# A change to a kernel

A Trainium2 kernel in raw Bass for eight cores. Each change is traced through the code before it is run; then its result is given, and at the end why.

## The inputs

The reference program's inputs, by name, type and shape, before any split over the cores:

~~~text
x: float32 [2, 256, 512]
ctx_4096: float32 [2, 512, 512]
L0_xattn_x1_scale: float32 [1]
L0_xattn_x1_zp: float32 [1]
L0_xattn_x2_scale: float32 [1]
L0_xattn_x2_zp: float32 [1]
L0_ffn_gate_w: float32 [1376, 512]
L0_ffn_up_w: float32 [1376, 512]
L0_ffn_down_w: float32 [512, 1376]
L0_ffn_gate_scale: float32 []
L0_ffn_up_scale: float32 []
L0_ffn_down_scale: float32 []
L1_xattn_Wq: float32 [512, 4096]
L1_xattn_Wk: float32 [512, 512]
L1_xattn_Wv: float32 [512, 512]
L1_xattn_Wo: float32 [4096, 512]
L1_ffn_gate_w: float32 [512, 8]
L1_ffn_expert_w: float32 [8, 512, 512]
L2_xattn_Wq: float32 [512, 4096]
L2_xattn_Wk: float32 [512, 1024]
L2_xattn_Wv: float32 [512, 1024]
L2_xattn_Wo: float32 [4096, 512]
L2_xattn_q_norm_w: float32 [128]
L2_xattn_k_norm_w: float32 [128]
L2_ffn_w1: int32 [5504, 64]
L2_ffn_s1: float32 [11008]
L2_ffn_w2: int32 [5504, 64]
L2_ffn_s2: float32 [11008]
L2_ffn_w3: int32 [5504, 64]
L2_ffn_s3: float32 [11008]
L3_xattn_Wq: float32 [512, 512]
L3_xattn_bq: float32 [512]
L3_xattn_Wk: float32 [512, 512]
L3_xattn_bk: float32 [512]
L3_ffn_router_weight: float32 [64, 512]
L3_ffn_router_bias: float32 [64]
L3_ffn_expert_bias: float32 [64, 512]
~~~

## The kernel

This version passes the check below. Parts that the changes do not touch are left out, as marked.

~~~python
from collections import Counter
from contextlib import ExitStack
import concourse.bass as bass
from concourse import mybir
F32 = mybir.dt.float32
F32R = mybir.dt.float32r
BF16 = mybir.dt.bfloat16
I32 = mybir.dt.int32
ALU = mybir.AluOpType
ACT = mybir.ActivationFunctionType
AX = mybir.AxisListType
CORES = 8
P = 128
B, SQ, D = 2, 256, 512
SC = 512
QUARTERS = CORES // B
OWN = SQ // QUARTERS
KT = D // P
TT = SQ // P
CT = SC // P
KV = SC + SQ
KVT = KV // P
HD = 128
HEADS = 32
KV_HEADS = {2: 4, 4: 8}
GROUPS = 8
PAIR = 2
INTER = 1376
IT = -(-INTER // P)
EXPERTS = 8
ROUTED = 64
GROUP = 64
HALF = GROUP // 2
HT = 12
ROUND = 1.5 * 2.0 ** 23
MID = 128.0
BIG = 3.0e38
MSB = (4, None, ALU.arith_shift_right)
LSB = (28, 28, ALU.logical_shift_left, ALU.arith_shift_right)
def tiles_of(block):
    return TT if block <= 4 else 1
def nibble_of(kind, column):
    return int((kind * HALF + column * INTER) % (2 * GROUP) >= GROUP)
def classes(kind, nibble):
    r = [x for x in range(4) if nibble_of(kind, x) == nibble]
    return slice(r[0], r[1] + 1, r[1] - r[0])
CHUNKS = [("w1", 0), ("w3", 0), ("w1", 1), ("w3", 1), ("w1", 2), ("w3", 2), *[("w2", k) for k in range(4)]]
BUFFERS = 3
SLOT = 2048
POOL_SHARE = {"w_gu": 0.75, "w_dn": 0, "w_o4": 0.5, "w_xk": 1}
def parts_of(n):
    return 3 if CHUNKS[n][0] == "w2" else 2
def scaled(n):
    return [("DM", n, i) for i in range(parts_of(n))]
def chunk_width(n):
    return 3 * D if CHUNKS[n][0] == "w2" else SLOT
def slot_of(load):
    return load[0]
def array_of(load):
    return load[1]
def width_of(load):
    return {"w_dn": D, "w_gu": SLOT // 2}.get(array_of(load), SLOT)
def piece(step):
    _, load, i, n = step
    size = width_of(load) // n
    share = POOL_SHARE.get(array_of(load), 0.625)
    return i * size, i * size + int(size * share), i * size + size
def lo_parts(step):
    lo, mid, hi = piece(step)
    return int(mid > lo) + int(mid < hi)
def split(load, n=1):
    return [(k, load, i, n) for i in range(n) for k in ("HI", "LO")]
def loaded(slot, array, row):
    load = (slot, array, row)
    return [("W", load), *split(load)]
def adds(step):
    k = step[0]
    if k == "W":
        return {"dma_" + slot_of(step[1]): 16}
    if k == "PK":
        return {f"dma_pk{step[1] % BUFFERS}": 16}
    if k == "SC":
        return {f"dma_scale{step[1] % 2}": 16}
    if k == "DS":
        return {"nib": 1}
    if k == "DM":
        return {"dq": 1}
    if k == "HI":
        return {"hi_" + slot_of(step[1]): 1}
    if k == "LO":
        return {"lo_" + slot_of(step[1]): lo_parts(step)}
    if k == "K":
        return {"g_full": 1, "g_done": 1, "hi": 1}
    if k == "KN":
        return {"g_full": 1, "g_done": 1, "k_sq": 1, "k_ln": 1, "k_r": 1}
    if k == "QT":
        return {"g_full": 1, "g_done": 1, "hi": 1, "q_sq": 1}
    if k == "QN":
        return {"g_full": 1, "g_done": 1, "q_ln": 1, "rq": 1}
    if k in ("V", "PV", "q"):
        return {"g_full": 1, "g_done": 1, "hi": 1}
    if k in ("Wo", "E", "gate", "qmm", "ck", "cq", "cpv", "rl", "rm", "fold4"):
        return {"g_full": 1, "g_done": 1}
    if k == "xnT":
        return {"t_full": 1, "t_done": 1, "hi": 1}
    if k in ("xqT", "xT", "ct", "rt"):
        return {"t_full": 1, "t_done": 1}
    if k == "S":
        return {"s_full": 1, "s_max": 1, "bias": 1}
    if k == "X":
        return {"exp": 1}
    if k == "R":
        return {"rinv": 1, "p_ready": 1}
    if k in ("T", "KT"):
        return {"t_full": 2, "t_done": 2, "hi": 2}
    if k == "GU":
        return {"g_full": 1, "g_done": 1, "silu": 1, "hi": 1, "inner": 1}
    if k == "GT":
        return {"i_full": 1, "silu": 1, "i_done": 1}
    if k == "D":
        return {"y_full": TT} if step[1] == IT - 1 else {"d_full": 1}
    if k == "D2":
        return {"d_full": 1}
    if k == "bn":
        return {"var": 1, "rstd": 1}
    if k == "xn":
        return {"xn": 1}
    return {}
class Counts:
    def __init__(self):
        self.value = Counter(g_done=2, t_done=2)
    def at(self, sem, more=0):
        return self.value[sem] + more
    def any(self, sem, more=0):
        return self.value[sem] + more > 0
    def even(self, sem, more=0):
        return (self.value[sem] + more) % 2
    def passed(self, step):
        self.value.update(adds(step))
def followed(block, jobs):
    out = []
    for tt in range(tiles_of(block)):
        out += [*jobs[tt], ("bn", block, tt)]
    return out + [("xn", block, tt) for tt in range(tiles_of(block))]
def turned(block):
    return [("xnT", tt) for tt in range(tiles_of(block))]
def start_steps():
    return [("start",), *followed(0, [[]] * TT), ("scale",), *[("xqT", tt) for tt in range(TT)], ("quantise",),
            *loaded("A", "w_gu", 0), ("sums",), *followed(1, [[("qmm", tt)] for tt in range(TT)]),
            ("W", ("dn0", "w_dn", 0)), ("W", ("B", "w_gu", 1))]
def ffn_steps():
    def gu(i):
        return [*loaded("AB"[i % 2], "w_gu", i)] if i < IT else []
    def dn(i):
        return [*loaded(f"dn{i % 2}", "w_dn", i)] if i < IT else []
    out = [("begin",), *turned(1), *split(("dn0", "w_dn", 0)), *split(("B", "w_gu", 1)), ("context",), ("GU", 0), *gu(2), *dn(1), ("W", ("C", "w_k2", 0))]
    beside = [*[[("lows", kt)] for kt in range(KT)], *[split(("C", "w_k2", 0), 4)[2 * i:2 * i + 2] for i in range(4)], [("gate_split",)]]
    for i in range(IT - 1):
        out += [("GU", i + 1), *gu(i + 3)]
        out += beside.pop(0) if beside else []
        if i + 1 == IT - 2:
            out += [*loaded("B", "w_v2", 0)]
        if i + 1 == IT - 1:
            out += [*loaded("A", "w_q2", 0)]
        out += [("D", i), *dn(i + 2)]
    return out + [("V", 0, 0), ("D", IT - 1), *followed(2, [[("Yadd", tt)] for tt in range(TT)])]
def attention1_steps():
    units = 8 * GROUPS
    per_kv = units // KV_HEADS[2]
    def brought(load, n):
        parts = split(load, n)
        return [[("W", load), *parts[0:2]], *[parts[i:i + 2] for i in range(2, 2 * n, 2)]]
    out = [("begin",), ("V", 1, 0), ("V", 2, 0), *turned(2), ("V", 3, 0), ("K", 0, 0), *[("V", m, 0) for m in range(CT, KVT)],
           *loaded("B", "w_o2", 0), ("K", 0, 1), ("q", 0, 0), ("q", 0, 1),
           ("S", 0), ("S", 1), ("X", 0), ("R", 0), ("X", 1), ("R", 1), ("K", 1, 0)]
    pieces = brought(("A", "w_q2", 1), 2)
    for u in range(units - 2):
        j, r = divmod(u, 8)
        more = j + 1 < GROUPS
        out += [("S", u + 2), ("T", u), ("X", u + 2)]
        if r == 0 and j:
            out += [("PV", 2 * j - 1)]
        if r == 1 and j:
            out += [("Wo", 2)]
        if r == 2 and j:
            out += [("Wo", 3)]
        if r == 3 and more:
            out += [("q", j + 1, 0)]
        if u % per_kv in (per_kv - 6, per_kv - 4) and per_kv < u < units - per_kv:
            out += [("K", u // per_kv + 1, (u % per_kv - per_kv + 6) // 2)]
        if u == 0:
            out += [("K", 1, 1)]
        if r == 5:
            out += [("PV", 2 * j)]
        if r == 6:
            out += [*([("q", j + 1, 1)] if more else []), ("Wo", 0)]
        if r == 7:
            out += [("Wo", 1)]
        if r == 2 and j:
            pieces = brought(("B", "w_o2", j), 4)
        if r == 6 and j + 2 < GROUPS:
            pieces = brought(("A", "w_q2", j + 2), 4)
        if r == 6 and j + 2 == GROUPS:
            pieces = brought(("A", "w_ex", 0), 4)
        out += [*(pieces.pop(0) if pieces else []), ("R", u + 2)]
    return out + [("W", ("B", "w_ex", 1)), ("W", ("A", "w_ex", 2)), ("T", units - 2), ("Wo", 0), ("T", units - 1), ("Wo", 1), ("PV", 2 * GROUPS - 1),
                  *followed(3, [[("Wo", 2)], [("Wo", 3)]])]
def experts_steps():
    loads = [("AB"[e % 2], "w_ex", e) for e in range(EXPERTS)] + [("A", "w_v4", 0)]
    keys = ("C", "w_k4", 0)
    out = [("begin",), *turned(3), *[("gate", tt) for tt in range(TT)], *split(loads[1])]
    for e in range(EXPERTS - 1):
        out += [("W", loads[n]) for n in (e + 3,) if n < len(loads)]
        out += [("E", e, tt) for tt in range(TT)] + split(loads[e + 2])
        out += [*([("W", keys)] if e == 0 else []), *(split(keys, 4)[2 * e - 2:2 * e] if e else [])]
    return out + followed(4, [[("E", EXPERTS - 1, tt)] for tt in range(TT)])
def attention2_steps():
    n_kv = KV_HEADS[4]
    half = n_kv // 2
    def queries(g):
        return ("B" if g == 0 else "A" if g % 2 else "Q", "w_q4", g)
    def of_queries(g):
        return [("W", queries(g))] if g < n_kv else []
    last_output = ("A", "w_o4", n_kv - 1)
    def of_output(g):
        return split(("B", "w_o4", g), 2) if g + 1 < n_kv else []
    def weights(slot, array, g):
        return [("W", (slot, array, g))] if g < n_kv else []
    def of(k, g):
        return [(k, g)] if g < n_kv else []
    def fill(g):
        if g >= half:
            return []
        return [("KN", m, 1) for m in range(2 * g + 2, 2 * g + 4)] if g < 2 else [("V", m, 1) for m in range(3 * g - 6, 3 * g - 3)]
    def scores(g):
        return [[[(k, u)] if g < n_kv else [] for k in "SXR"] for u in (2 * g, 2 * g + 1)]
    second_k = ("C", "w_k4", 1)
    (s0, x0, r0), (s1, x1, r1) = scores(0)
    out = [("begin",), ("KN", 0, 0), ("W", queries(0)), ("KN", 1, 0), *turned(4),
           ("KN", 2, 0), ("KN", 3, 0), *[("V", m, 0) for m in range(CT)], *[("KN", m, 0) for m in range(CT, KVT)],
           ("W", queries(1)), ("W", second_k), ("KT", 0), ("V", CT, 0), *split(second_k, 2), ("W", ("C", "w_v4", 1)), ("QT", 0), ("W", ("B", "w_o4", 0)),
           ("V", CT + 1, 0), ("W", queries(2)),
           ("QN", 0), *s0, *s1, *x0, *r0, *x1, *r1,
           ("KN", 0, 1), ("KT", 1), ("KN", 1, 1), ("QT", 1), ("W", queries(3))]
    second = split(("C", "w_v4", 1), 2)
    for g in range(n_kv):
        (s0, x0, r0), (s1, x1, r1) = scores(g + 1)
        extra = {half - 1: [[("PK", 0), ("SC", 0)], [("PK", 1)]],
                 half: [[("DS", 0)], [("SC", 1), ("PK", 2)]],
                 half + 1: [[("W", last_output), ("DS", 1), ("PK", 3)], []],
                 half + 2: [[("DS", 2), ("PK", 4)], []],
                 half + 3: [[("DS", 3), ("PK", 5)], []]}.get(g, [[], []])
        b = of_output(g)
        mid = {half + 1: [*scaled(0), ("SC", 2)], half + 2: [*scaled(1), ("SC", 3)], half + 3: split(last_output, 2)}.get(g, [])
        after = [*scaled(2), ("SC", 4)] if g == half + 3 else []
        out += [("T", 2 * g), *of("QN", g + 1), *s0, ("T", 2 * g + 1), *s1, *x0, *x1, *r0, *r1, *mid,
                *([("Wo", g - 1)] if g else []), *after, *of("KT", g + 2), *of("QT", g + 2), *of_queries(g + 4),
                *(second[2:] if g == 2 else []), *b[0:1], ("PV", g), *b[1:2],
                *extra[0], *fill(g), *b[2:], *(weights("B", "w_o4", g + 1) if g + 2 < n_kv else []), *(second[0:2] if g == 1 else []), *extra[1]]
    return out + [("Wo", n_kv - 1), *followed(5, [[("fold4",)]])]
def ffn2_steps():
    keys, queries, rows = ("B", "w_xk", 0), ("Q", "w_xq", 0), ("C", "ctx_rows", 0)
    def dequantised(n):
        return [("DS", n), *scaled(n)]
    out = [("begin",), ("W", keys), ("W", queries), *scaled(3), ("SC", 5), ("PK", 6), ("xT", 5), *split(keys, 2),
           *dequantised(4), ("SC", 6), ("PK", 7), *dequantised(5), ("SC", 7), ("PK", 8), ("GT", 0),
           *dequantised(6), ("SC", 8), ("PK", 9), *dequantised(7), ("SC", 9), ("GT", 1), ("W", rows),
           *dequantised(8), *dequantised(9), ("GT", 2), ("ck", 0), *[("D2", kind) for kind in range(4)]]
    return out + followed(6, [[("fold",)]]) + [("ck", 1), ("ck", 2)]
def cross_steps():
    return [("begin",), ("xT", 6), ("ck", 3), ("cq",), ("cs",), ("ct",), *followed(7, [[("cpv",)]])]
def router_steps():
    return [("begin",), ("xT", 7), ("rl",), ("choose",), ("rx",), ("rt",), ("rm",)]
def blocks_of_steps(blocks):
    return [start_steps(), ffn_steps(), attention1_steps(), experts_steps(), attention2_steps(), ffn2_steps(),
            cross_steps(), router_steps()][:blocks]
def build_program(nc, ins, out, blocks=8):
    ctx = ExitStack()
    with ctx:
        sems = {}
        def sem(name):
            if name not in sems:
                sems[name] = ctx.enter_context(nc.semaphore(name))
            return sems[name]
        def sb(scope, name, shape, dt=F32):
            return scope.enter_context(nc.sbuf_tensor(name, shape, dt))
        def pair(scope, name, shape):
            return (sb(scope, name + "_hi", shape, F32R), sb(scope, name + "_lo", shape, F32R))
        X = sb(ctx, "X", [P, TT, D])
        H = pair(ctx, "H", [P, KT, KV])
        raw = {s: sb(ctx, "raw_" + s, [P, SLOT]) for s in "AB"}
        w = {"B": pair(ctx, "w_B", [P, SLOT])}
        ident = sb(ctx, "ident", [P, P])
        both = sb(ctx, "both", [P, P])
        ones = sb(ctx, "ones", [P, 2])
        ones_bf = sb(ctx, "ones_bf", [P, P], BF16)
        neg_half = sb(ctx, "neg_half", [P, 8])
        small = sb(ctx, "small", [P, 7])
        moments = sb(ctx, "moments", [P, TT, 6])
        mean_var = sb(ctx, "mean_var", [P, TT, 2])
        var = sb(ctx, "var", [P, TT])
        rstd = sb(ctx, "rstd", [P, TT])
        qk_w = sb(ctx, "qk_w", [P, 3])
        eps = sb(ctx, "eps", [P, 1])
        gate_raw = sb(ctx, "gate_raw", [P, KT, EXPERTS])
        gate_w = pair(ctx, "gate_w", [P, KT, EXPERTS])
        top = sb(ctx, "top", [P, 4])
        nbias = sb(ctx, "nbias", [P, 4])
        rsum = sb(ctx, "rsum", [P, 4])
        rinv = sb(ctx, "rinv", [P, 4])
        with ExitStack() as scope:
            for s in "AC":
                w[s] = pair(scope, "w_" + s, [P, SLOT])
        with ExitStack() as scope:
            raw["Q"] = sb(scope, "raw_Q", [P, SLOT])
            dq4 = sb(scope, "dq4", [P, SLOT])
            dq1 = sb(scope, "dq1", [P, SLOT])
            dq2 = sb(scope, "dq2", [P, SLOT])
        with ExitStack() as scope:
            sb(scope, "under_ffn1", [P, 4 * SLOT])
            raw["C"] = sb(scope, "raw_C", [P, SLOT])
            xn = sb(scope, "xn", [P, TT, D])
            ctx_raw = sb(scope, "ctx_raw", [P, CT, D])
            ctxT_raw = sb(scope, "ctxT_raw", [P, KT, SC])
            ctx_q = sb(scope, "ctx_q", [P, CT, D], BF16)
            xq_T = sb(scope, "xq_T", [P, KT, TT * P], BF16)
            derived = sb(scope, "derived", [P, 8])
            cz = sb(scope, "cz", [P, D])
            row_bias = sb(scope, "row_bias", [P, TT])
            q_tmp = sb(scope, "q_tmp", [P, D])
            inner = [pair(scope, f"inner{i}", [P, TT * P]) for i in range(2)]
            gated = sb(scope, "gated", [P, TT * P])
            silu = sb(scope, "silu", [P, TT * P])
            for i in range(2):
                raw[f"dn{i}"] = sb(scope, f"raw_dn{i}", [P, D])
                w[f"dn{i}"] = pair(scope, f"w_dn{i}", [P, D])
        with ExitStack() as scope:
            sb(scope, "under_attention1", [P, 4 * SLOT])
            OX = pair(scope, "OX", [P, 2, PAIR * SQ])
            PT = [pair(scope, f"PT{i}", [P, KVT, PAIR * SQ]) for i in range(2)]
            VX = pair(scope, "VX", [P, KVT, D])
            KX = [pair(scope, f"KX{i}", [P, KV]) for i in range(2)]
            QX = pair(scope, "QX", [P, 2, PAIR * SQ])
            prob = [sb(scope, f"prob{i}", [P, KV]) for i in range(2)]
        with ExitStack() as scope:
            sb(scope, "under_experts", [P, 5 * SLOT + TT * D])
            WIDE = EXPERTS + 6
            padded = sb(scope, "padded", [P, TT, WIDE])
            top8 = sb(scope, "top8", [P, TT, 8])
            left = sb(scope, "left", [P, TT, WIDE])
            chosen = sb(scope, "chosen", [P, TT, EXPERTS])
            ntop = sb(scope, "ntop", [P, TT])
            e_exp = sb(scope, "e_exp", [P, TT, EXPERTS])
            e_sum = sb(scope, "e_sum", [P, TT])
            e_inv = sb(scope, "e_inv", [P, TT])
            e_w = sb(scope, "e_w", [P, TT, EXPERTS])
        OWN4 = 4 * OWN
        with ExitStack() as scope:
            sb(scope, "under_attention2", [P, 5 * SLOT])
            XO = sb(scope, "XO", [P, KT, OWN])
            sb(scope, "beside_XO", [P, KT, OWN])
            PT4 = pair(scope, "PT4", [P, KVT, OWN4])
            VX4_0 = pair(scope, "VX4_0", [P, KVT, D])
            k_nat = [sb(scope, f"k_nat{i}", [P, KVT, 4, HD]) for i in range(2)]
            VX4 = [VX4_0, pair(scope, "VX4_1", [P, KVT, D])]
            KX4 = pair(scope, "KX4", [P, KV])
            OX4 = sb(scope, "OX4", [P, 4, 2 * OWN], F32R)
            QX4 = pair(scope, "QX4", [P, OWN4])
            prob4 = [sb(scope, f"prob4{i}", [P, KV]) for i in range(2)]
            k_ss = [sb(scope, f"k_ss{i}", [P, 4]) for i in range(2)]
            k_r = [sb(scope, f"k_r{i}", [P, 4]) for i in range(2)]
            q_sq = sb(scope, "q_sq", [P, OWN4])
            qvar = sb(scope, "qvar", [P, 2])
            rq = [sb(scope, f"rq{i}", [P, 2]) for i in range(2)]
        with ExitStack() as scope:
            sb(scope, "under_ffn2", [P, 5 * SLOT + TT * D - D])
            dq6 = sb(scope, "dq6", [P, 3 * D])
            dq7 = sb(scope, "dq7", [P, 3 * D])
            pk = [sb(scope, f"pk{i}", [P, 3 * D], I32) for i in range(BUFFERS)]
            scales = [sb(scope, f"scale{i}", [P, SLOT]) for i in range(2)]
            dq3 = sb(scope, "dq3", [P, SLOT])
            dq9 = sb(scope, "dq9", [P, 3 * D])
            KC = sb(scope, "KC", [P, KT, SC])
            dq5 = sb(scope, "dq5", [P, SLOT])
            inT = sb(scope, "inT", [P, HT, 2 * OWN])
            XP = sb(scope, "XP", [P, KT, OWN])
            silu2 = [sb(scope, f"silu2{i}", [P, 4, OWN]) for i in range(2)]
            XC = sb(scope, "XC", [P, KT, OWN])
            QC = sb(scope, "QC", [P, KT, P])
            bias_c = sb(scope, "bias_c", [P, 2, KT])
            stat_c = sb(scope, "stat_c", [P, 4])
            prob_c = sb(scope, "prob_c", [P, SC])
            PC = sb(scope, "PC", [P, CT * P])
            XR = sb(scope, "XR", [P, KT * P])
            r_raw = sb(scope, "r_raw", [P, KT, ROUTED])
            r_bias = sb(scope, "r_bias", [P, ROUTED])
            eb_raw = sb(scope, "eb_raw", [ROUTED, D])
            r_log = sb(scope, "r_log", [P, ROUTED])
            r_exp = sb(scope, "r_exp", [P, ROUTED])
            r_sc = sb(scope, "r_sc", [P, ROUTED])
            r_left = sb(scope, "r_left", [P, ROUTED])
            r_dense = sb(scope, "r_dense", [P, ROUTED])
            r_top = sb(scope, "r_top", [P, 8])
            r_stat = sb(scope, "r_stat", [P, 5])
            r_T = sb(scope, "r_T", [ROUTED, P])
            dq = [raw["C"], dq1, dq2, dq3, dq4, dq5, dq6, dq7, raw["A"], dq9]
        acc4 = X[:, 1, :]
        banks = ctx.enter_context(nc.psum_tensor("banks", [P, 8, 512], F32))
        flat = banks[:, :, :].rearrange("p b n -> p (b n)")
        S = [flat[:, 1024 * i:1024 * i + KV] for i in range(2)]
        Y = [banks[:, i, :] for i in range(4)]
        T = [banks[:, 4 + i, :] for i in range(2)]
        G = [banks[:, 6 + i, :] for i in range(2)]
        GU2 = [[Y[2], Y[3]], [Y[0], Y[1]]]
        SPAN = {0: (0, SC), 1: (SC, KV)}
        def latents(h, kt, tt):
            return h[:, kt, SC + tt * P:SC + tt * P + P]
        def latents_all(h, tt):
            return h[:, :, SC + tt * P:SC + tt * P + P]
        def f32(ap):
            return ap.bitcast(F32)
        def hi_half(stacked):
            return stacked[:, :, 0:OWN]
        def lo_half(stacked):
            return stacked[:, :, OWN:2 * OWN]
        def both_halves(ap):
            return ap.rearrange("p k (s n) -> p k s n", s=2)
        def two_copies(ap):
            return ap.unsqueeze(1).to_broadcast([P, 2, OWN])
        def twice(ap):
            return ap.unsqueeze(2).to_broadcast([P, ap.shape[1], 2, OWN])
        small_names = {n: i for i, n in enumerate(("s1", "z1", "s2", "z2", "gate", "up", "down"))}
        def sc(name):
            i = small_names[name]
            return small[:, i:i + 1]
        def probs(block, u):
            return (prob if block == 2 else prob4)[u % 2]
        def turned_probs(block, u, part, half):
            if block == 2:
                return PT[u // 4 % 2][part][:, 3 * half:3 * half + 3, (u % 4) * P:(u % 4) * P + P]
            return PT4[part][:, 3 * half:3 * half + 3, (u % 2) * P:(u % 2) * P + P]
        def values(block, m, chunk, part):
            return (VX if block <= 2 else VX4[chunk])[part][:, m, :]
        def pairs_of(bank):
            return bank.rearrange("p (t w n) -> p t w n", w=2, n=OWN)
        def walk(c, do):
            for block, steps in enumerate(blocks_of_steps(blocks)):
                for s in steps:
                    do(s, block)
                    c.passed(s)
        block = ctx.enter_context(nc.Block())
        @block.sync
        def _(sp):
            c = Counts()
            def do(step, block):
                k = step[0]
                if k == "start":
                    sp.dma_start(small[:, :], ins["small"]).then_inc(sem("dma_small"), 16)
                    sp.dma_start(X[:, :, :], ins["x"].rearrange("(t p) d -> p t d", p=P)).then_inc(sem("dma_x"), 16)
# ... lines 460 to 464 left out
                elif k == "W":
# ... lines 466 to 473 left out
                    sp.dma_start(raw[slot][:, 0:n], ins[dram][i]).then_inc(sem("dma_" + slot), 16)
                elif k in ("PK", "SC"):
                    n = step[1]
                    which, ch = CHUNKS[n]
                    if n < (BUFFERS if k == "PK" else 2):
                        sp.wait_ge(sem("g_full"), c.at("g_full"))
                        sp.wait_ge(sem("t_full"), c.at("t_full"))
                    elif k == "PK":
                        sp.wait_ge(sem("nib"), c.at("nib"))
                    else:
                        sp.wait_ge(sem("dq"), c.at("dq"))
                    if k == "PK":
                        m = 3 * D if which == "w2" else SLOT // 2
                        sp.dma_start(pk[n % BUFFERS][:, 0:m], ins["packed_" + which][ch]).then_inc(sem(f"dma_pk{n % BUFFERS}"), 16)
# ... lines 488 to 501 left out
        def _(pe):
            c = Counts()
            def mm3(o, a, b, start, stop):
                nc.tensor.matmul(o, a[0], b[0], start=start, stop=False)
                nc.tensor.matmul(o, a[0], b[1], start=False, stop=False)
                return nc.tensor.matmul(o, a[1], b[0], start=False, stop=stop)
            def stacked2(o, a, b, start, stop):
                nc.tensor.matmul(o, a, b[0], start=start, stop=False)
                return nc.tensor.matmul(o, a, b[1], start=False, stop=stop)
            def folded(o, a):
                return nc.tensor.matmul(o, a, both[:, 0:OWN], start=True, stop=True)
            keys_done, queries_done = {}, {}
            keys_turned, turned_at, heads_out, dequantised, landed = {}, {}, {}, {}, {}
            def over(pair_, f):
                return tuple(f(t) for t in pair_)
            def bank_g():
                pe.wait_ge(sem("g_done"), c.at("g_done", -1))
                return G[c.even("g_full")]
            def bank_t(more=0):
                pe.wait_ge(sem("t_done"), c.at("t_done", more - 1))
                return T[c.even("t_full", more)]
            def weights(slot):
                pe.wait_ge(sem("lo_" + slot), c.at("lo_" + slot))
                return w[slot]
            def do(step, block):
# ... lines 527 to 535 left out
                    m.then_inc(sem("t_full"), 1)
# ... lines 537 to 553 left out
                elif k == "GU":
                    i = step[1]
                    w_ = weights("AB"[i % 2])
                    if i == 0:
                        pe.wait_ge(sem("t_done"), c.at("t_done"))
                    g = bank_g()
                    for which in range(2):
                        for kt in range(KT):
                            at = kt * 2 * P + which * P
                            m = mm3(g[:, which * SQ:which * SQ + SQ], over(w_, lambda t: t[:, at:at + P]),
                                    over(H, lambda h: h[:, kt, SC:KV]), kt == 0, kt == KT - 1)
                    m.then_inc(sem("g_full"), 1)
                elif k == "D":
                    i = step[1]
                    w_ = weights(f"dn{i % 2}")
                    pe.wait_ge(sem("inner"), c.at("inner", 0 if i == IT - 1 else -1))
                    for tt in range(TT):
# ... lines 571 to 576 left out
                elif k in ("V", "KN"):
                    _, m_, chunk = step
                    w_ = weights("C" if k == "KN" or chunk else "B" if block <= 2 else "A")
                    if m_ == 0:
                        pe.wait_ge(sem("ctx_lo"), KT)
# ... lines 582 to 590 left out
                elif k == "K":
                    _, g_, n = step
                    w_ = weights("C")
                    lo, hi = SPAN[n]
                    if n == 1 and g_ == 0:
# ... lines 596 to 612 left out
                        m.then_inc(sem("t_full"), 1)
                elif k == "q":
                    _, j, half = step
                    w_ = weights("A")
                    g = bank_g()
                    queries_done[half] = c.at("g_done", 1)
                    for h in range(2):
                        for kt in range(KT):
                            at = kt * D + (2 * half + h) * HD
                            m = mm3(g[:, h * SQ:h * SQ + SQ], over(w_, lambda t: t[:, at:at + HD]),
                                    over(H, lambda t: t[:, kt, SC:KV]), kt == 0, kt == KT - 1)
                    m.then_inc(sem("g_full"), 1)
                elif k == "W":
                    landed[step[1][1:]] = c.at("dma_" + step[1][0], 16)
                elif k == "QT":
                    g_ = step[1]
                    slot = "B" if g_ == 0 else "A" if g_ % 2 else "Q"
# ... lines 630 to 637 left out
                    m.then_inc(sem("g_full"), 1)
                elif k == "QN":
                    pe.wait_ge(sem("q_sq"), c.at("q_sq"))
                    g = bank_g()
# ... lines 642 to 664 left out
                elif k == "T":
# ... lines 666 to 670 left out
                    for half in range(2):
# ... lines 672 to 675 left out
                        m.then_inc(sem("t_full"), 1)
                elif k == "PV":
                    n = step[1]
                    pe.wait_ge(sem("t_done"), turned_at[4 * n + 3 if block == 2 else 2 * n + 1])
# ... lines 680 to 688 left out
                    m.then_inc(sem("g_full"), 1)
                elif k == "Wo" and block == 2:
                    half, tt = divmod(step[1], 2)
                    w_ = weights("B")
                    if tt == 0:
                        pe.wait_ge(sem("g_done"), heads_out[0])
# ... lines 695 to 699 left out
                    m.then_inc(sem("g_full"), 1)
                elif k == "Wo":
                    w_ = weights("A" if step[1] == KV_HEADS[4] - 1 else "B")
                    pe.wait_ge(sem("g_done"), heads_out[0])
                    g = bank_g()
# ... lines 705 to 724 left out
                elif k == "E":
                    _, e, tt = step
                    w_ = weights("AB"[e % 2])
                    g = bank_g()
                    for kt in range(KT):
# ... lines 730 to 755 left out
                elif k == "ck":
                    dt = step[1]
                    w_ = weights("B")
                    g = bank_g()
                    for kt in range(KT):
                        m = mm3(g, over(w_, lambda t: t[:, kt * D + dt * P:kt * D + dt * P + P]),
                                over(H, lambda h: h[:, kt, 0:SC]), kt == 0, kt == KT - 1)
                    m.then_inc(sem("g_full"), 1)
                elif k == "cq":
# ... lines 765 to 782 left out
                    m.then_inc(sem("t_full"), 1)
# ... lines 784 to 800 left out
                    nc.tensor.transpose(t[0:ROUTED, 0:P], r_dense[:, :], ident[:, :]).then_inc(sem("t_full"), 1)
# ... lines 802 to 806 left out
            def units_ahead(block, u, units):
                if block == 2:
                    return min(1, units - 1 - u)
                return 1 - u % 2
            walk(c, do)
        @block.scalar
        def _(act):
            c = Counts()
            copy = nc.scalar.activation
            def do(step, block):
# ... lines 817 to 819 left out
                elif k == "scale":
                    act.wait_ge(sem("derived"), 1)
                    act.wait_ge(sem("dma_ctx"), 16)
                    for kt in range(CT):
                        copy(ctx_raw[:, kt, :], ctx_raw[:, kt, :], ACT.Identity, bias=sc("z2"), scale=derived[:, 1:2])\
                            .then_inc(sem("scaled"), 1)
                elif k == "xqT":
                    tt = step[1]
                    act.wait_ge(sem("t_full"), c.at("t_full", 1))
                    copy(xq_T[:, :, tt * P:tt * P + P], T[c.even("t_full")].rearrange("p (k n) -> p k n", k=KT), ACT.Copy)\
                        .then_inc(sem("t_done"), 1)
                elif k == "context":
                    act.wait_ge(sem("dma_ctxT"), 16)
                    for kt in range(KT):
                        copy(H[0][:, kt, 0:SC], ctxT_raw[:, kt, :], ACT.Copy).then_inc(sem("ctx_hi"), 1)
                elif k == "begin":
                    if block == 5:
# ... lines 837 to 851 left out
                    act.wait_ge(sem("t_full"), c.at("t_full", 1))
# ... lines 853 to 860 left out
                    act.wait_ge(sem("t_full"), c.at("t_full", 1))
# ... lines 862 to 895 left out
                elif k == "KT":
                    for half in range(2):
                        act.wait_ge(sem("t_full"), c.at("t_full", half + 1))
                        at = slice(3 * P * half, 3 * P * half + 3 * P)
                        copy(KX4[0][:, at], T[c.even("t_full", half)][:, 0:3 * P], ACT.Copy, scale=qk_w[:, 2:3]).then_inc(sem("hi"), 1)
                elif k == "QN":
                    act.wait_ge(sem("g_done"), c.at("g_done", 1))
                    copy(qvar[:, :], qvar[:, :], ACT.Ln).then_inc(sem("q_ln"), 1)
                    act.wait_ge(sem("q_ln"), c.at("q_ln", 1))
                    copy(rq[step[1] % 2][:, :], qvar[:, :], ACT.Exp, scale=-0.5).then_inc(sem("rq"), 1)
                elif k == "q":
                    act.wait_ge(sem("g_full"), c.at("g_full", 1))
                    copy(QX[0][:, step[2], :], G[c.even("g_full")], ACT.Copy, scale=HD ** -0.5).then_inc(sem("hi"), 1)
                elif k == "QT":
                    act.wait_ge(sem("g_full"), c.at("g_full", 1))
                    g = G[c.even("g_full")][:, 0:OWN4]
# ... lines 912 to 921 left out
                elif k == "T":
                    u = step[1]
                    for half in range(2):
                        act.wait_ge(sem("t_full"), c.at("t_full", half + 1))
                        src = T[c.even("t_full", half)][:, 0:3 * P].rearrange("p (k n) -> p k n", k=3)
                        copy(turned_probs(block, u, 0, half), src, ACT.Copy).then_inc(sem("hi"), 1)
                elif k == "PV":
                    act.wait_ge(sem("g_full"), c.at("g_full", 1))
                    g = G[c.even("g_full")]
# ... lines 931 to 944 left out
                    act.wait_ge(sem("t_full"), c.at("t_full", 1))
                    copy(PC[:, :], T[c.even("t_full")], ACT.Copy).then_inc(sem("t_done"), 1)
# ... lines 947 to 950 left out
                    act.wait_ge(sem("t_full"), c.at("t_full", 1))
                    copy(r_T[:, :], T[c.even("t_full")][0:ROUTED, 0:P], ACT.Copy).then_inc(sem("t_done"), 1)
            walk(c, do)
        @block.vector
        def _(dve):
# ... lines 956 to 958 left out
            def chain(instruction):
                chained[0] += 1
                instruction.then_inc(sem("dve"), 1)
                dve.wait_ge(sem("dve"), chained[0])
            ts, tt_, stt = nc.vector.tensor_scalar, nc.vector.tensor_tensor, nc.vector.scalar_tensor_tensor
            def split_lo(dst, src, hi_, done, more=1):
                dve.wait_ge(sem("hi"), c.at("hi", more))
                tt_(dst, src, f32(hi_), ALU.subtract).then_inc(sem(done), 1)
            def rounded(dst, src, last):
                chain(ts(src, src, 0.0, 255.0, ALU.max, ALU.min))
                last(ts(dst, src, ROUND, ROUND + MID, ALU.add, ALU.subtract))
            def do(step, block):
                k = step[0]
                if k == "start":
# ... lines 973 to 975 left out
                    d = derived
                    nc.vector.reciprocal(d[:, 0:1], sc("s1"))
                    nc.vector.reciprocal(d[:, 1:2], sc("s2"))
                    ts(d[:, 2:3], sc("z1"), -1.0, MID, ALU.mult, ALU.add)
                    ts(d[:, 3:4], sc("z2"), -1.0, MID, ALU.mult, ALU.add)
                    chain(tt_(d[:, 4:5], sc("s1"), sc("s2"), ALU.mult))
                    stt(d[:, 5:6], d[:, 2:3], float(SC), d[:, 3:4], ALU.mult, ALU.mult).then_inc(sem("derived"), 1)
                    dve.wait_ge(sem("derived"), 1)
                elif k == "bn":
# ... lines 985 to 1008 left out
                elif k == "quantise":
                    for kt in range(CT):
                        dve.wait_ge(sem("scaled"), kt + 1)
                        rounded(ctx_q[:, kt, :], ctx_raw[:, kt, :], lambda i_: i_.then_inc(sem("cq"), 1))
                elif k == "begin":
# ... lines 1014 to 1071 left out
                elif k == "q":
                    half = step[2]
                    dve.wait_ge(sem("hi"), c.at("hi", 1))
                    stt(QX[1][:, half, :], G[c.even("g_full")], HD ** -0.5, f32(QX[0][:, half, :]), ALU.mult, ALU.subtract)\
                        .then_inc(sem("g_done"), 1)
                elif k == "QT":
                    dve.wait_ge(sem("q_sq"), c.at("q_sq", 1))
                    stt(QX4[1][:, :], G[c.even("g_full")][:, 0:OWN4], HD ** -0.5, f32(QX4[0][:, :]), ALU.mult, ALU.subtract)\
                        .then_inc(sem("g_done"), 1)
                elif k == "QN":
                    dve.wait_ge(sem("g_full"), c.at("g_full", 1))
                    ts(qvar[:, :], G[c.even("g_full")][:, 0:2], 1.0 / HD, 1e-6, ALU.mult, ALU.add).then_inc(sem("g_done"), 1)
# ... lines 1084 to 1100 left out
                elif k == "T":
                    u = step[1]
                    for half in range(2):
                        src = T[c.even("t_full", half)][:, 0:3 * P].rearrange("p (k n) -> p k n", k=3)
                        hi_, lo_ = (turned_probs(block, u, part, half) for part in range(2))
                        split_lo(lo_, src, hi_, "t_done", more=half + 1)
                elif k == "PV":
                    g = G[c.even("g_full")]
                    if block == 2:
                        hi_, lo_ = (t[:, step[1] % 2, :] for t in OX)
                        split_lo(lo_, g, hi_, "g_done")
                    else:
                        split_lo(lo_half(OX4), g[:, 0:OWN4].rearrange("p (h n) -> p h n", n=OWN), hi_half(OX4), "g_done")
                elif k == "Wo" and block == 2:
                    tt = step[1] % 2
                    dve.wait_ge(sem("g_full"), c.at("g_full", 1))
                    dve.wait_ge(sem("g_done"), c.at("g_done"))
                    tt_(X[:, tt, :], G[c.even("g_full")], X[:, tt, :], ALU.add).then_inc(sem("g_done"), 1)
                elif k == "Wo":
                    dve.wait_ge(sem("g_full"), c.at("g_full", 1))
                    if step[1] == 0:
# ... lines 1122 to 1155 left out
                elif k == "E":
# ... lines 1157 to 1159 left out
                    stt(X[:, tt, :], G[c.even("g_full")], e_w[:, tt, e:e + 1], X[:, tt, :], ALU.mult, ALU.add)\
                        .then_inc(sem("g_done"), 1)
                elif k == "DS":
                    n = step[1]
                    if n == 0:
# ... lines 1165 to 1167 left out
                    else:
                        dve.wait_ge(sem("g_full"), c.at("g_full"))
                        dve.wait_ge(sem("t_full"), c.at("t_full"))
                    dve.wait_ge(sem(f"dma_pk{n % BUFFERS}"), brought["PK", n])
                    numbers = dq[n][:, 0:chunk_width(n)].bitcast(I32)
                    for nibble, shift in enumerate((MSB, LSB)):
                        if CHUNKS[n][0] == "w2":
                            r = classes(CHUNKS[n][1], nibble)
                            src, dst = (t.rearrange("p (m r d) -> p m r d", m=3, r=4)[:, :, r, :] for t in (pk[n % BUFFERS][:, :], numbers))
                        else:
                            src = pk[n % BUFFERS][:, 0:SLOT // 2].rearrange("p (t h) -> p t h", t=2)
                            dst = numbers.rearrange("p (t b h) -> p t b h", t=2, b=2)[:, :, nibble, :]
                        i_ = ts(dst, src, *shift)
                    i_.then_inc(sem("nib"), 1)
                elif k == "DM":
# ... lines 1183 to 1185 left out
                    dve.wait_ge(sem("nib"), c.at("nib"))
                    dve.wait_ge(sem(f"dma_scale{n % 2}"), brought["SC", n])
                    tt_(dq[n][:, at], dq[n][:, at].bitcast(I32), scales[n % 2][:, at], ALU.mult).then_inc(sem("dq"), 1)
                elif k in ("PK", "SC"):
                    dma = f"dma_pk{step[1] % BUFFERS}" if k == "PK" else f"dma_scale{step[1] % 2}"
                    brought[step] = c.at(dma, 16)
                elif k == "ck":
# ... lines 1193 to 1233 left out
        def _(pool):
            c = Counts()
            def hi_part(dst, src):
                return nc.gpsimd.tensor_scalar(dst, src, 1.0, 1.0, ALU.mult, ALU.mult)
            def lo_part(dst, src, hi_):
                return nc.gpsimd.tensor_tensor(dst, src, f32(hi_), ALU.subtract)
            def split(parts, src, own, done):
                hi_part(parts[0], src).then_inc(sem(own), 1)
                split_count[0] += 1
                pool.wait_ge(sem(own), split_count[0])
                lo_part(parts[1], src, parts[0]).then_inc(sem(done), 1)
            split_count = [0]
            def do(step, block):
                k = step[0]
                if k == "start":
# ... lines 1249 to 1253 left out
                    pool.wait_ge(sem("blank"), 1)
                    nc.gpsimd.affine_select(out=ident[:, :], in_=ident[:, :], compare_op=ALU.not_equal, fill=1.0, base=0,
                                            pattern=[[-1, P]], channel_multiplier=1).then_inc(sem("const"), 1)
                    pool.wait_ge(sem("const"), 1)
# ... lines 1258 to 1265 left out
                elif k == "lows":
                    kt = step[1]
                    pool.wait_ge(sem("ctx_hi"), kt + 1)
                    lo_part(H[1][:, kt, 0:SC], ctxT_raw[:, kt, :], H[0][:, kt, 0:SC]).then_inc(sem("ctx_lo"), 1)
                elif k == "gate_split":
                    pool.wait_ge(sem("dma_gate"), 16)
                    split((gate_w[0][:, :, :], gate_w[1][:, :, :]), gate_raw[:, :, :], "pool", "gate_split")
                elif k == "LO":
                    slot, (at, end, _) = slot_of(step[1]), piece(step)
# ... lines 1275 to 1288 left out
def kernel(**inputs):
# ... lines 1290 to 1294 left out
    def tiled(w):
        return w.reshape(-1, P, w.shape[-1]).transpose(1, 0, 2).reshape(P, -1)
    def columns(w, n):
        return np.stack([tiled(w[:, at:at + n]) for at in range(0, w.shape[1], n)])
    def padded_rows(w, n):
        return np.concatenate([w, np.zeros((n - w.shape[0], *w.shape[1:]), w.dtype)])
# ... lines 1301 to 1306 left out
    def packed_up(i):
        p = padded_rows(v[f"L2_ffn_w{i}"].reshape(INTER, 2, 2, GROUP), INTER + 1)[real]
        return p.transpose(2, 3, 1, 0).reshape(P, 2, 3, D).transpose(2, 0, 1, 3).reshape(3, P, -1)
    def scales_up(i):
        s = padded_rows(v[f"L2_ffn_s{i}"].reshape(INTER, 2, 2, 2), INTER + 1)[real]
        s = np.repeat(s.transpose(2, 1, 3, 0).reshape(2, KT, -1), GROUP, axis=0)
        return s.reshape(P, KT, 3, D).transpose(2, 0, 1, 3).reshape(3, P, -1)
# ... lines 1314 to 1316 left out
    def kinds(a, at, end):
        a = np.concatenate([a.reshape(-1), np.zeros(1, a.dtype)])[np.where(inside, at, end)]
        return a.reshape(4, 3, P, D).transpose(0, 2, 1, 3).reshape(4, P, -1)
# ... lines 1320 to 1345 left out
    for b in range(B):
        c4 = v["ctx_4096"][b]
        by_batch.append({"ctx": np.ascontiguousarray(c4), "ctx_rows": np.ascontiguousarray(tiled(c4)[None]),
                         "ctxT": np.ascontiguousarray(c4.T.reshape(KT, P, SC).transpose(1, 0, 2))})
    for core in range(CORES):
        b, quarter = divmod(core, QUARTERS)
# ... lines 1352 to 1354 left out
    ins = {k[3:]: nc.dram_tensor(k, a.shape, _mybir.dt.from_np(a.dtype), kind="ExternalInput").ap() for k, a in in_maps[0].items()}
    out = nc.dram_tensor("out", (OWN, D), F32, kind="ExternalOutput").ap()
# ... lines 1357 to 1360 left out
~~~

## The check

Each version is built for the chip and then run in the instruction-level simulator with its race detector on. The run must end, and the outputs must be finite and agree with the reference within bounds. A version can fail by a data race, a semaphore race, a deadlock, NaN or inf, wrong values, a read of memory that it has not written, or a refusal by the build. The simulator fills memory that was never written with NaN and refuses most reads of bytes that still belong to an earlier tile.

## Change 1, to the kernel above

~~~diff
--- before.py
+++ after.py
@@ -245,18 +245,15 @@
     second = split(("C", "w_v4", 1), 2)
     for g in range(n_kv):
         (s0, x0, r0), (s1, x1, r1) = scores(g + 1)
-        extra = {half - 1: [[("PK", 0), ("SC", 0)], [("PK", 1)]],
-                 half: [[("DS", 0)], [("SC", 1), ("PK", 2)]],
-                 half + 1: [[("W", last_output), ("DS", 1), ("PK", 3)], []],
-                 half + 2: [[("DS", 2), ("PK", 4)], []],
-                 half + 3: [[("DS", 3), ("PK", 5)], []]}.get(g, [[], []])
         b = of_output(g)
-        mid = {half + 1: [*scaled(0), ("SC", 2)], half + 2: [*scaled(1), ("SC", 3)], half + 3: split(last_output, 2)}.get(g, [])
-        after = [*scaled(2), ("SC", 4)] if g == half + 3 else []
-        out += [("T", 2 * g), *of("QN", g + 1), *s0, ("T", 2 * g + 1), *s1, *x0, *x1, *r0, *r1, *mid,
-                *([("Wo", g - 1)] if g else []), *after, *of("KT", g + 2), *of("QT", g + 2), *of_queries(g + 4),
-                *(second[2:] if g == 2 else []), *b[0:1], ("PV", g), *b[1:2],
-                *extra[0], *fill(g), *b[2:], *(weights("B", "w_o4", g + 1) if g + 2 < n_kv else []), *(second[0:2] if g == 1 else []), *extra[1]]
+        numbers = [("DS", g - half)] if g >= half else []
+        later = {half - 1: [("PK", 0), ("SC", 0), ("PK", 1)], half: [("SC", 1), ("PK", 2)], half + 1: [("W", last_output), ("PK", 3)],
+                 half + 2: [("PK", 4)], half + 3: [("PK", 5)]}.get(g, [])
+        mid = {half + 1: [*scaled(0), ("SC", 2)], half + 2: [*scaled(1), ("SC", 3)], half + 3: [*split(last_output, 2), *scaled(2), ("SC", 4)]}.get(g, [])
+        out += [("T", 2 * g), *of("QN", g + 1), *s0, ("T", 2 * g + 1), *s1, *x0, *x1, *r0, *r1,
+                *([("Wo", g - 1)] if g else []), *of("KT", g + 2), *b, *numbers, *of("QT", g + 2), *of_queries(g + 4), *mid,
+                *(second[2:] if g == 2 else []), ("PV", g), *later, *fill(g),
+                *(weights("B", "w_o4", g + 1) if g + 2 < n_kv else []), *(second[0:2] if g == 1 else [])]
     return out + [("Wo", n_kv - 1), *followed(5, [[("fold4",)]])]
 def ffn2_steps():
     keys, queries, rows = ("B", "w_xk", 0), ("Q", "w_xq", 0), ("C", "ctx_rows", 0)
~~~

### Trace

1. The diff, in order, all in `attention2_steps` (`n_kv` = 8, `half` = 4).
 - The `extra` dictionary goes. `numbers` places DS0..DS3 at g = 4..7, after `b` and before QT. This touches `dq[0..3]`, `pk`, `nib`.
 - `later` places PK/SC/W after PV: g=3 PK0, SC0, PK1; g=4 SC1, PK2; g=5 W last_output, PK3; g=6 PK4; g=7 PK5.
 - `mid` moves from before `Wo` to after QT and `of_queries`. At g=7 it absorbs the old `after` (DM2, SC4). This touches `scales`, `dq`, `raw_A`, `w_A`.
 - All four parts of `b` now follow KT. Before, HI0 preceded PV, LO0 followed it, and HI1/LO1 followed `fill`. This touches `w_B`, `hi_B`, `lo_B`.
 - `fill`, the B load and `second[0:2]` keep their relative order.

2. Is every step still emitted exactly once? Old: PK0..5, SC0..4, DS0..3, DM0..2, one W and one split of last_output. New: PK 0,1 / 2 / 3 / 4 / 5; SC 0 / 1 / 2 / 3 / 4; DS 0..3; DM0 at g=5, DM1 at g=6, DM2 at g=7. The sets match, so `ffn2_steps`, which begins with `scaled(3)`, SC5, PK6, finds the same totals.

3. Memory map, in 4-byte elements from the common base of the scopes. `w_A` 0–4096, `w_C` 4096–8192; `raw_Q` 0–2048, `dq4` 2048–4096, `dq1` 4096–6144, `dq2` 6144–8192; `raw_C` (= `dq[0]`) 8192–10240. Attention 2: `PT4` 10752–13824, `VX4_0` 13824–19968, `k_nat0` 19968–23040, `k_nat1` 23040–26112, `VX4_1` 26112–32256. ffn2: `under_ffn2` is 10752, so `pk0` 13824, `pk1` 15360, `pk2` 16896–18432, `scale0` 18432–20480, `scale1` 20480–22528, `dq3` 22528–24576.

4. PK1 now comes before `fill(3)`. Does it overwrite live data? `pk1` covers 15360–16896, inside `VX4_0` hi, whose last reader is PV 3. PK1 has n < 3, so SP runs `sp.wait_ge(sem("g_full"), c.at("g_full"))`, and that count includes PV 3 because the step follows it. `fill(3)` is V 3..5 of chunk 1, writing `VX4_1` from 26112. There is no overlap. PK0 and SC0 hold the same place after PV 3. SC1 and `k_nat0`: KT 3, the last reader of heads 0..3, runs at g=1 and lies under the `t_full` wait.

5. Refill of `pk`. PK3 at g=5 writes `pk0` and waits `nib` at its current count, 2 (DS0, DS1). DS0 was its reader. PK4 waits nib 3 and needs DS1; PK5 waits 4 and needs DS2. PK6 in ffn2 waits 4 and needs DS3. Each wait is at least as strong as needed.

6. Does each DS find its numbers? DS1 at g=5 uses `brought["PK", 1]`, set at g=3; DS2 at g=6 uses PK2 from g=4; DS3 at g=7 uses PK3 from g=5, value 32 on `dma_pk0`. DS0 at g=4 uses PK0 at 16. No key is missing. PK3 is issued only after nib 2, hence after DS0 has passed its wait of 16, so two loads never share a wait on that semaphore.

7. Do the DS targets still hold live data at the earlier place? `dq1` is `w_C` hi. Its last PE reader is V 5 of chunk 1 at g=3. DS1 at g=5 waits `g_full` and `t_full` at their counts, which cover it. DS2 on `w_C` lo is the same. DS3 at g=7 writes `dq3`, over the end of `k_nat0` and the start of `k_nat1`. The last transposes of these are KT 7, listed at g=5 and covered by `t_full`. DS0 writes `raw_C`; its waits are left out, but the last split that reads `raw_C`, `second[2:]`, is at g=2, before either place of DS0.

8. The scaling. DM0 at g=5 comes after DS1 and waits `nib` 2, both increments already queued on the same engine ahead of it, and `brought["SC", 0]` = 16. SC2 then waits `dq` at 2, both parts of DM0, before refilling `scale0`. DM1 uses SC1 (g=4), then SC3 waits dq 4. DM2 at g=7 uses SC2 at 32, then SC4 waits `dq` at 4+2 = 6. No scale buffer is refilled under a reader.

9. `b` moved forward: can HI overwrite `w_B` while PE reads it? The reader is Wo(g-1), and `b` stays after it. The waits of HI are left out. If they count `g_full` with an offset, losing QT or PV between could matter. At g=6, though, `of("KT", 8)` and `of("QT", 8)` were empty while `of_output(6)` was not, so the old code ran HI0 directly behind Wo 5. At g=1..5 the new order has at most KT between, the same `g_full` distance. HI1 now lacks PV before it, but it has the same count as HI0, which already covers Wo. At g=0 there is no Wo, and `w_B` has no reader among this block's preceding steps.

10. `lo_B` is raised by two engines. Does any wait fall between LO0 and LO1? `weights("B")` is called for Wo at g+1, after the whole split, and the next B load follows all of `b`. Steps between are now none at all. The wait is met only by the full total.

11. last_output. W is at g=5 after PV 5, later than QT 7, the last user of `raw_A` as queries. Its split at g=7 writes `w_A`, whose hi is `raw_Q`; QT 6 at g=4 was the last reader of `raw_Q`. Wo 7 reads it afterwards through `weights("A")`. DM2 and SC4 touch neither.

12. Could the new order deadlock? For SP at g=5: SC2 waits DM0; DM0 waits SC0, DS0 and DS1; DS1 waits PK1 and PE up to Wo 4 and KT 7. PE needs evacuations listed earlier than DS1, through `bank_g` and `bank_t`. HI/LO of B 5 need the B load issued at the end of g=4, ahead of SC2 in the SP order. At g=7, split(last_output) needs the load from g=5, ahead of PK3. Every printed wait points to an earlier step or its own step, on each engine's walk of the same list, so no cycle forms.

13. PSUM. The steps that count `g_full` keep the order QN, Wo, QT, PV, then KN or V, and T and KT keep theirs for `t_full`. DS, DM, PK, SC, HI and LO add nothing to those, so `c.even` gives the same banks. No new operand form appears.

14. Weighing. The riskiest access is the early `numbers` write of DS1..DS3 over `w_C` and `k_nat`, closed by `dve.wait_ge(sem("g_full"), c.at("g_full"))` and its `t_full` twin. The early HI on `w_B` rests partly on left-out waits, with the g=6 trip of the passing order as support. No fault was found, and the forecast is a pass.

Verdict before the run: it passes the check (chance of passing: 88 in 100).

### Result

The version passed the check.

## Why change 1 passed

A near version failed with a data race:

~~~text
RaceCondition: Single-core race (core 0)
WRITE(pk0) without proper synchronization with prior op READ(VX4_0_hi) which is PE instruction #2988, but this WRITE is only synchronized with PE instructions through #2970. The current op is SDMA packets on HWDGE queue of SP (qSPDynamicHW) engines 0,1,2,3,4,5,6,7,8,9,10,11,12,13,14,15 (#70 on engine 0).
Prior Instruction I-4005 :  PE Matmult out=[dt.float32@banks_set+3584:[[4096, 128], [1, 256]]] in=[dt.float32r@PT4_lo_set:[[1536, 128], [1, 256]], dt.float32r@VX4_0_hi_set+384:[[3072, 128], [1, 128]]] start_tensor_calc=False stop_tensor_calc=False tile_size=(128, 128) tile_position=(0, 0) 
[cut]
~~~

From that version to this one:

~~~diff
--- before.py
+++ after.py
@@ -246,16 +246,13 @@
     for g in range(n_kv):
         (s0, x0, r0), (s1, x1, r1) = scores(g + 1)
-        extra = {half - 1: [[("PK", 0), ("SC", 0)], [("PK", 1)]],
-                 half: [[("DS", 0)], [("SC", 1), ("PK", 2)]],
-                 half + 1: [[("W", last_output), ("DS", 1), ("PK", 3)], []],
-                 half + 2: [[("DS", 2), ("PK", 4)], []],
-                 half + 3: [[("DS", 3), ("PK", 5)], []]}.get(g, [[], []])
         b = of_output(g)
-        mid = {half + 1: [*scaled(0), ("SC", 2)], half + 2: [*scaled(1), ("SC", 3)], half + 3: split(last_output, 2)}.get(g, [])
-        after = [*scaled(2), ("SC", 4)] if g == half + 3 else []
+        numbers = [("DS", g - half)] if g >= half else []
+        later = {half - 1: [("PK", 0), ("SC", 0), ("PK", 1)], half: [("SC", 1), ("PK", 2)], half + 1: [("W", last_output), ("PK", 3)],
+                 half + 2: [("PK", 4)], half + 3: [("PK", 5)]}.get(g, [])
+        mid = {half + 1: [*scaled(0), ("SC", 2)], half + 2: [*scaled(1), ("SC", 3)], half + 3: [*split(last_output, 2), *scaled(2), ("SC", 4)]}.get(g, [])
         out += [("T", 2 * g), *of("QN", g + 1), *s0, ("T", 2 * g + 1), *s1, *x0, *x1, *r0, *r1,
-                *([("Wo", g - 1)] if g else []), *of("KT", g + 2), *b, *(weights("B", "w_o4", g + 1) if g + 2 < n_kv else []), *extra[0],
-                *of("QT", g + 2), *of_queries(g + 4), *mid, *after,
-                *(second[2:] if g == 2 else []), ("PV", g), *fill(g), *(second[0:2] if g == 1 else []), *extra[1]]
+                *([("Wo", g - 1)] if g else []), *of("KT", g + 2), *b, *numbers, *of("QT", g + 2), *of_queries(g + 4), *mid,
+                *(second[2:] if g == 2 else []), ("PV", g), *later, *fill(g),
+                *(weights("B", "w_o4", g + 1) if g + 2 < n_kv else []), *(second[0:2] if g == 1 else [])]
     return out + [("Wo", n_kv - 1), *followed(5, [[("fold4",)]])]
 def ffn2_steps():
~~~

The place most easily broken is the load of `pk0` at g = 3. `pk0` starts at 13824, the first element of the hi part of `VX4_0`, which ends at 16896, and `PV 3` is its last reader. For n below `BUFFERS`, SP runs `sp.wait_ge(sem("g_full"), c.at("g_full"))`, and that count holds only the steps listed before the load. The rule comes from the code: the place in the list sets the number waited for.

This version writes `("PV", g), *later`, so the count at PK 0, SC 0 and PK 1 includes PV 3.

The near version had `*extra[0]`, which held PK 0 and SC 0, before `*of("QT", g + 2)` and `("PV", g)`. Its wait was two `g_full` counts lower, lacking QT 5 and PV 3. The message names the pair: WRITE(pk0) against a PE matmul reading `VX4_0_hi_set+384`, which is head 3, at #2988, with synchronization only through #2970. PK 1 already stood behind PV there.

The early DS steps hold as well. DS 1 to DS 3 wait for `g_full` and `t_full` at their own places, after V 5 of chunk 1 (g = 3) and KT 7 (g = 5). SC 2, SC 3 and SC 4 wait for `dq` at 2, 4 and 6.

On a chip. No chip run of this version is shown, and a pass in the simulator leaves that open.

The trace in hindsight. Step 4 decided it: it ties the loads into the space of `VX4_0` to a count that includes PV 3. Step 10 is false in "Steps between are now none at all": `split(load, 2)` gives HI0, LO0, HI1, LO1, so HI1 stands between the two LO steps. The wait for Wo still follows both.

Steps 7 (the waits of DS 0) and 9 (the waits of HI, and which buffer QT 0 reads) rested on left-out lines. The pass settles both for the simulator.

To carry over. When a step list is reordered and waits use counts taken at the step's own place, check that each load over reused space still stands after the last reader of the old tile, here PK 0 after PV 3.
